# A change to a kernel

A Trainium2 kernel in raw Bass. Each change is traced through the code before it is run; then its result is given, and at the end why.

## The inputs

The reference program's inputs, by name, type and shape:

~~~text
x: float32 [6250, 96]
src: int32 [200000]
dst: int32 [200000]
edge_attr_96: float32 [200000, 96]
L0_gnn_W: float32 [96, 96]
L0_gnn_att_src: float32 [96]
L0_gnn_att_dst: float32 [96]
L0_gnn_bias: float32 [96]
L1_gnn_W_pre: float32 [96, 96]
L1_gnn_b_pre: float32 [96]
L1_gnn_W1: float32 [96, 96]
L1_gnn_b1: float32 [96]
L1_gnn_W2: float32 [96, 96]
L1_gnn_b2: float32 [96]
~~~

## The kernel

This version passes the check below. Parts that the changes do not touch are left out, as marked.

~~~python
from contextlib import ExitStack
import concourse.bass as bass
from concourse import mybir
FP32 = mybir.dt.float32
INT32 = mybir.dt.int32
INT16 = mybir.dt.int16
BF16 = mybir.dt.bfloat16
ALU = mybir.AluOpType
ACT = mybir.ActivationFunctionType
AX = mybir.AxisListType
P = 128
TILES = 8
SLOTS = 5
RING = 3
WIN = 72
SLIM = 40
# ... lines 17 to 19 left out
SLOPE = 0.2
EPS = 1e-5
CB = 4
BOOKED = 5
# ... lines 24 to 29 stand in the diff
    GE = P * TILES
    GROUPS = -(-E // GE)
    ROUNDS = (GROUPS - 1) // SLOTS
    LAST = GROUPS - 1
    LAST_E = E - LAST * GE
    LAST_T = next(t for t in range(1, TILES + 1) if LAST_E % t == 0 and LAST_E // t <= P)
    assert LAST == ROUNDS * SLOTS and LAST_T == TILES // 2
    D1 = D + 1
    D2 = D + 2
# ... lines 39 to 41 left out
    assert LAST_N <= P and CHUNKS % RING == 1
    FULL = N // P
    NP = CHUNKS * CN
    assert NP >= N + WIN
    SLIM_G = SLIM_ROUNDS * SLOTS
    TG = GROUPS - SLIM_G
    TAB_G = (SLIM_G, TG)
    EVEN = TG // 16 * 16
    assert SLIM_G <= TG <= P and 1 < SLIM_ROUNDS < ROUNDS and EVEN < TG - 1
    MB = 3
    MN = MB * P
    MCHUNKS = -(-(FULL + 1 - CB) // MB)
    REST_B = FULL + 1 - MCHUNKS * MB
    assert REST_B == CB == 4
# ... lines 56 to 58 left out
    assert 0 < LAST_P < N - FULL * P
    STORED = 16 * (MCHUNKS + 5)
    DUE = 16
    assert MCHUNKS < DUE
    MAXW = -(-(N - 1) // SLIM)
    BITS = N.bit_length()
    ctx = ExitStack()
    with ctx:
        def sb(name, shape, dt=FP32):
            return ctx.enter_context(nc.sbuf_tensor(name, shape, dt))
        def sem(name):
            return ctx.enter_context(nc.semaphore(name))
        def sems(name, n):
# ... lines 72 to 77 stand in the diff
        acc = sb("acc", [D1, NP])
        x1 = sb("x1", [P, NP // P, D2])
        src_i = sb("src_i", [P, 2, SLOTS, TILES], INT32)
        src_last = sb("src_last", [P, LAST_T], INT32)
        dst_i = sb("dst_i", [P, 2, SLOTS, TILES], INT32)
        rows = sb("rows", [P, SLOTS, TILES * D2])
        attr = sb("attr", [P, SLOTS, TILES * D])
# ... lines 85 to 96 left out
        onehot_x = sb("onehot_x", [P, TILES * WIN])
        no_node = sb("no_node", [P, TILES], INT32)
# ... lines 99 to 119 left out
        rows_next = hot[:, :, :, :].rearrange("p s i e -> p (s i e)").bitcast(FP32)[:, 0:SLOTS * TILES * D2]\
# ... lines 121 to 133 left out
        dsts = attr[0:TG, :, :].rearrange("p s n -> p (s n)")[:, 0:2 * GE].bitcast(INT32)\
            .rearrange("p (k e) -> p k e", k=2)
        score = attr[:, :, :].rearrange("p s n -> p (s n)")[:, 0:SLOTS * TILES * WIN].rearrange("p (u n) -> p u n", u=SLOTS)
        further_other = attr[:, SLOTS - 1, 0:TILES * WIN]
        assert SLOTS * TILES * WIN <= (SLOTS - 1) * TILES * D
        low = sb("low", [TG, 2])
        high = sb("high", [TG, 2])
        steps_i = sb("steps_i", [TG, 2, MAXW], INT32)
        more = sb("more", [TG, 2, MAXW])
        extra = sb("extra", [TG, 2])
        line = sb("line", [1, 2, GROUPS])
        upto = sb("upto", [1, GROUPS])
        run = sb("run", [1, GROUPS])
        win_tab = sb("win_tab", [1, 3, GROUPS + 1], INT32)
        group_no = sb("group_no", [TG, 2], INT32)
        chunk_end = sb("chunk_end", [TG, MCHUNKS], INT32)
# ... lines 150 to 152 left out
        ready = onehot[0:1, :, :].rearrange("p s n -> p (s n)")[:, 0:ROUNDS * MCHUNKS]\
            .rearrange("p (r c) -> p r c", c=MCHUNKS)
        ready_n = sb("ready_n", [1, ROUNDS + 2])
        due_tab = sb("due_tab", [1, ROUNDS + 1], INT32)
# ... lines 157 to 160 left out
        assert max(b - a for a, b in zip(PIECE, PIECE[1:])) <= PART and ERA % HOTS == 0 and HC >= BOOKED * P
        key_i = sb("key_i", [P, NB], INT32)
# ... lines 163 to 167 left out
        assert at_got + BOOKED * D <= 2 * NP
        h32 = node[:, 0:at_tab].rearrange("p (a d) -> p a d", d=D)
        tab = node[:, at_tab:at_src].bitcast(BF16).rearrange("p (a k d) -> p a k d", k=3, d=D)
        src_all = node[:, at_src:at_src16].bitcast(INT32)
        src16 = node[:, at_src16:at_got].bitcast(INT16).rearrange("p (r e) -> p r e", r=3)
        got = node[:, at_got:at_got + BOOKED * D].rearrange("p (u d) -> p u d", d=D)
        pair = ctx.enter_context(nc.psum_tensor("pair", [P, 2, 512], FP32))
        bank = [ctx.enter_context(nc.psum_tensor(f"bank{i}", [P, 512], FP32)) if i not in (3, 4) else pair[:, i - 3, :]
                for i in range(8)]
        AT_LINES, AT_WINDOWS, AT_DUE, AT_SCORE = 5, 6, 8, 10
        assert AT_SCORE < CHUNKS - 1
        parts = [(0, 1), (1, 2), (2, 4), (4, 6), (6, 8), (8, CHUNKS - 1)]
        s_x = sems("s_x", len(parts) + 1)
        s_w0 = sem("s_w0")
        s_last = sem("s_last")
# ... lines 183 to 228 left out
        class Edge:
            def __init__(self, n):
                self.src = sems(f"e{n}_src", SLOTS)
                self.dst = sems(f"e{n}_dst", SLOTS)
                self.attr = sems(f"e{n}_attr", SLOTS)
                self.rows = sems(f"e{n}_rows", SLOTS)
                self.free = sem(f"e{n}_free")
                self.pad = sem(f"e{n}_pad")
                self.acc = sem(f"e{n}_acc")
# ... lines 238 to 258 left out
        g_src = sem("g_src")
# ... lines 260 to 264 left out
        e0, e1 = Edge(0), Edge(1)
        t0, tx = Top("t0"), Top("tx")
        x0_acc, x1_acc = sem("x0_acc"), sem("x1_acc")
        x0_v, x1_v = sem("x0_v"), sem("x1_v")
        e0_far = sem("e0_far")
        e0_part = sem("e0_part")
# ... lines 271 to 276 stand in the diff
        p_src, p_dst = bank[5][:, 0:TILES], bank[5][:, P:P + WIN]
        def p_slope(w, n=TILES):
            return pair[:, 0:n // (TILES // 2), 0:TILES // 2 * w].rearrange("p h (j n) -> p h j n", n=w)
        p_node, p_node2 = bank[6], bank[7]
        p_half, p_half2, p_half3 = (bank[6], bank[7]), (bank[5], bank[2]), (bank[0], bank[1])
        p_line = bank[7][0:1, 0:2 * GROUPS]
        p_begun = bank[7][0:2 * MCHUNKS, 2 * GROUPS:2 * GROUPS + TG]
        p_since = bank[7][0:1, 0:2 * MCHUNKS]
        p_acc1, px_acc1 = bank[6][0:D, MN:MN + WIN], bank[6][0:D, 0:WIN]
# ... lines 286 to 288 left out
        assert SLOTS <= 5 and MN + WIN <= 512
        def place0(u, it):
            return rows_next[:, u, :] if second(it) else rows[:, u, :]
        def rows0(u, it):
            return place0(u, it).rearrange("p (j d) -> p j d", j=TILES)
        def rows1(u):
            return rows[:, u, 0:TILES * D].rearrange("p (j d) -> p j d", j=TILES)
        def tiles_of(g):
            return LAST_T if g is LAST else TILES
        def wide(t, w, n=TILES):
            return t[:, 0:n * w].rearrange("p (j n) -> p j n", j=n)
        def over_tiles(t, w, n=TILES):
            return t[:, None, :].broadcast_to([P, n, w])
        def over_window(t, w, n=TILES):
            return t[:, 0:n, None].broadcast_to([P, n, w])
# ... lines 304 to 307 left out
        def columns(c):
            return bass.ds(c * CN, CN)
        def first(it):
            return isinstance(it, int) and it == 0
        def second(it):
            return isinstance(it, int) and it == 1
        def x_here(eng, c):
            for i, (a, b) in enumerate(parts):
# ... lines 316 to 319 left out
        def groups(eng, body, after_round=None, alone=0):
# ... lines 321 to 327 left out
            with eng.Fori(alone, SLIM_ROUNDS - 1) as it:
                one(it, SLIM, SLIM)
            one(SLIM_ROUNDS - 1, SLIM, WIN)
            with eng.Fori(SLIM_ROUNDS, ROUNDS - 1) as it:
                one(it, WIN, WIN)
            one(ROUNDS - 1, WIN, WIN)
            return body(LAST, ROUNDS, 0, (WIN,))
        def later(g, it, u, k):
            if it is ROUNDS or (it is ROUNDS - 1 and u + k > SLOTS):
                return None
            return g + k, it + (u + k) // SLOTS, (u + k) % SLOTS
        def named(it, u, ws):
            return f"{u}_{ws[0]}_{isinstance(it, int)}_{it is ROUNDS}_{first(it)}_{second(it)}"
        due_regs = {}
        def due_chunks(eng, k):
            return eng.value_load(due_tab[0:1, bass.ds(k, 1)], min_val=0, max_val=(MCHUNKS + 1) * DUE)
        def due(eng, k, body, packed=None):
            if packed is None:
                packed = due_chunks(eng, k)
            with eng.If((packed & (DUE - 1)) > 0):
# ... lines 348 to 352 left out
                with eng.Fori(0, eng.snap(n_reg, min_val=0, max_val=MCHUNKS)):
                    body(eng.snap(chunk_reg, min_val=0, max_val=MCHUNKS - 1))
                    eng.reg_add(chunk_reg, chunk_reg, 1)
        def rest(eng, body, last, packed=None):
            due(eng, ROUNDS, body, packed)
# ... lines 358 to 360 left out
        def nodes(c, blocks):
            return bass.ds(c * MN, blocks * P)
        def every_chunk(*stages):
            for t in range(-max(lead for lead, _ in stages), CHUNKS):
                for lead, body in stages:
# ... lines 366 to 371 stand in the diff
                at = (it % 2) * SLOTS * TILES + u * TILES
                return flat[:, at:at + TILES]
            at = eng.snap((it & 1) * (SLOTS * TILES) + u * TILES, min_val=0, max_val=(2 * SLOTS - 1) * TILES)
            return flat[:, bass.ds(at, TILES)]
        def rounds(eng, body, alone):
            for it in range(alone):
                body(it, it % 2)
            with eng.Fori(alone // 2, (ROUNDS - 1) // 2) as pair:
                for k in range(2):
                    body(pair * 2 + k, k)
            body(ROUNDS - 1, (ROUNDS - 1) % 2)
        assert (ROUNDS - 1) % 2 == 0 and ROUNDS % 2 == 1
# ... lines 384 to 401 stand in the diff
        MARKED = ((0, 1), (2, 3), (4,), (5, 6), (7,))
        FETCHED = ((0, 1), (2, 3), (4,), (5,), (6, 7))
        def piece(c):
            return slice(PIECE[c], PIECE[c + 1])
        class Steps:
            def __init__(self, eng, s, base, most):
                self.eng, self.s, self.base, self.n, self.most = eng, s, base, 0, most
            def step(self, ins):
                self.n += 1
                assert self.n <= self.most
# ... lines 412 to 415 left out
                self.n += 1
                self.eng.sem_inc(self.s, 1)
            def link(self, ins):
                self.step(ins)
# ... lines 420 to 425 stand in the diff
            def indices(u):
                sp.dma_start(src_i[:, 0, u, :], src[u * GE:(u + 1) * GE].rearrange("(p j) -> p j", j=TILES))\
                    .then_inc(e0.src[u], 16)
            def round_of(to, of, it, k, landed, ahead=0):
                sp.dma_start(to[:, k, :, :], of_round(of, it, ahead).rearrange("u (p j) -> p u j", j=TILES))\
                    .then_inc(landed, 16)
            indices(0)
            sp.dma_start(w0x[0:D, 0:D], w0).then_inc(s_w0, 16)
            sp.dma_start(att[:, 0:1], att_src.rearrange("(d a) -> d a", a=1)).then_inc(s_w0, 16)
            sp.dma_start(att[:, 1:2], att_dst.rearrange("(d a) -> d a", a=1)).then_inc(s_w0, 16)
            for i, (a, b) in enumerate(parts[:-1]):
# ... lines 437 to 443 left out
            round_of(dst_i, dst, 0, 0, e0.dst[0])
            sp.wait_ge(e0.src[0], 16)
            round_of(src_i, src, 1, 1, e0.src[0])
# ... lines 447 to 449 left out
            sp.dma_start(w2s[:, :], w2).then_inc(s_w, 16)
            sp.dma_start(b1s[:, :], b1.rearrange("(d a) -> d a", a=1)).then_inc(s_w, 16)
            sp.dma_start(b2s[:, :], b2.rearrange("(d a) -> d a", a=1)).then_inc(s_w, 16)
# ... lines 453 to 459 stand in the diff
                    sp.wait_ge(a_row, c + 1)
                    sp.dma_start(table0[bass.ds(c * CN, CN), :].rearrange("(b p) d -> p b d", p=P),
# ... lines 462 to 472 stand in the diff
                if it is ROUNDS - 1:
                    return
                if first(it):
                    sp.wait_ge(e0.dst[0], 16)
# ... lines 477 to 513 stand in the diff
            def store_end(dram, stored):
                for a, b in ((0, LAST_P), (LAST_P, N - FULL * P)):
                    sp.dma_start(dram[FULL * P + a:FULL * P + b, :], by_block(rowt[:, 0, :])[a:b, REST_B - 1, :])\
                        .then_inc(stored, 16)
            def load_table(c):
# ... lines 519 to 521 left out
                sp.dma_start(h32[:, a:full, :], table1[a * P:full * P, :].rearrange("(a p) d -> p a d", p=P))\
                    .then_inc(landed, 16)
                if full < b:
                    sp.dma_start(h32[0:N - FULL * P, FULL, :], table1[FULL * P:N, :]).then_inc(landed, 16)
            def load1(it, k):
                for u in range(SLOTS):
                    load_attr(it * SLOTS + u, it, u)
                    if u == 0 and not first(it):
                        load_booked_src(it)
                    if first(it) and u == SLOTS - 2:
                        sp.wait_ge(m_g, MCHUNKS + 1)
                        store_half(table1, m_st)
                        sp.wait_ge(m_g, MCHUNKS + 2)
# ... lines 535 to 540 stand in the diff
                    sp.wait_ge(m_st, STORED)
                    for c in range(ERA):
                        load_table(c)
            store_table()
# ... lines 545 to 557 stand in the diff
            store_end(out, f_st)
        @block.gpsimd
        def _(pool):
            pool.memset(ident[:, :], 0.0).then_inc(s_const, 1)
# ... lines 562 to 566 left out
            pool.iota(steps_i[:, 0, :], pattern=[[SLIM, MAXW]], base=SLIM, channel_multiplier=0)
            pool.iota(steps_i[:, 1, :], pattern=[[WIN, MAXW]], base=WIN, channel_multiplier=0).then_inc(s_const, 1)
            pool.iota(key_i[:, :], pattern=[[P, NB]], base=0, channel_multiplier=1)
            pool.iota(iota[:, 0:CN], pattern=[[1, CN]], base=0, channel_multiplier=0).then_inc(s_const, 1)
# ... lines 571 to 581 stand in the diff
                        pool.wait_ge(e0.src[u], 16)
                        for j in range(TILES):
                            row_gather(rows0(u, it)[:, j, 0:D], x, src_i[:, 0, u, j:j + 1], e0.rows[u])
                        continue
                    if u == 0:
                        pool.wait_ge(e0.src[0], 16 * (it + 1))
                        pool.sem_inc(g_go, 1)
                    if second(it):
# ... lines 590 to 592 left out
                        pool.wait_ge(e0.rows[u], 16 * TILES)
                    else:
                        pool.wait_ge(e0.acc, it * SLOTS + u + 1)
                        pool.sem_inc(g_go, 1)
                    for j in range(TILES):
                        row_gather(place0(u, it)[:, j * D2:(j + 1) * D2], table0, src_i[:, k, u, j:j + 1], e0.rows[u])
            def gather1(it, k):
                pool.wait_ge(e1.src[0], 16 * (it + 1))
# ... lines 601 to 615 stand in the diff
                for a, b in ((0, EVEN), (EVEN, n)):
                    act.dma_start(dsts[a:b, k, :],
                                  dst[(k * SLIM_G + a) * GE:(k * SLIM_G + b) * GE].rearrange("(p e) -> p e", e=GE))\
                        .then_inc(s_dsts, 16)
            tail = E - LAST * GE
            rep = 64
            assert (GE - tail) % rep == 0 and tail >= rep
            act.dma_start(dsts[TG - 1:TG, 1, 0:tail], dst[LAST * GE:E].rearrange("(p e) -> p e", p=1))\
                .then_inc(s_dsts, 16)
            act.dma_start(dsts[TG - 1:TG, 1, tail:GE].rearrange("p (a b) -> p a b", b=rep),
                          dst[E - rep:E].rearrange("(p a b) -> p a b", p=1, a=1)
                          .broadcast_to([1, (GE - tail) // rep, rep])).then_inc(s_dsts, 16)
# ... lines 628 to 634 left out
            def turned(c, u, r):
                act.wait_ge(a_t, c + 1)
                act.activation(acc[0:D, columns(c)], bank[6][0:D, :], ACT.Copy).then_inc(a_tc, 1)
# ... lines 638 to 642 left out
            every_chunk((1, turned), (0, columns0))
            act_lo = [act.alloc_register(f"window{u}") for u in range(SLOTS)]
            def away(g, it, u, w):
                first = act.value_load(win_tab[0:1, 0, bass.ds(g, 1)], min_val=0, max_val=(MAXW + 1) << BITS)
# ... lines 647 to 653 stand in the diff
                for j in range(tiles_of(g)):
                    last = act.activation(wide(other, w)[:, j, :], iota[:, bass.ds(lo, w)], ACT.Square,
                                          scale=FAR, bias=far_dst[:, u, j:j + 1])
                last.then_inc(t0.away, 1)
            def given(g, it, u, w):
                lo = act.snap(act_lo[u], min_val=0, max_val=N - 1)
                act.wait_ge(t0.shift, g + 1)
                act.activation(p_dst[:, 0:w], adst[:, bass.ds(lo, w)], ACT.Copy)
                if first(it):
                    act.wait_ge(e0_score, g + 1)
                else:
                    act.wait_ge(e0.rows[u], gathered(g, it))
# ... lines 666 to 670 left out
            def weights(g, it, u, ws):
# ... lines 672 to 677 left out
                further = act.value_load(win_tab[0:1, 1, bass.ds(g, 1)], min_val=0, max_val=MAXW)
                with act.If(further > 0):
                    before = act.value_load(win_tab[0:1, 2, bass.ds(g, 1)], min_val=0, max_val=GROUPS * MAXW)
                    with act.Fori(0, further) as k:
                        act.wait_ge(tx.score, before + k + 1)
                        act.activation(fade_x[:, 0:w], drop[:, 0:w], ACT.Exp)
                        act.activation(onehot_x[:, 0:TILES * w], further_score[:, 0:TILES * w], ACT.Exp).then_inc(tx.w, 1)
# ... lines 685 to 693 left out
            def middle(c, blocks=MB):
# ... lines 695 to 704 left out
                act.activation(x1[:, bass.ds(c * MB, blocks), 0:D], by_block(xs[:, 0, :])[:, 0:blocks, :], ACT.Copy)
# ... lines 706 to 708 left out
                act.activation(acc[0:D, nodes(c, blocks)], colw[0:D, 0, 0:blocks * P], ACT.Copy).then_inc(m_acc, 1)
# ... lines 710 to 714 left out
                store(table1, c, m_st)
            def store(dram, c, stored):
                act.dma_start(dram[bass.ds(c * MN, MN), :].rearrange("(b p) d -> p b d", p=P),
# ... lines 718 to 721 left out
            def middle_last(c):
                table_for(ACT.Tanh, 0)
                for k, (a, b) in enumerate(HALVES):
# ... lines 725 to 733 left out
                for k, (a, b) in enumerate(HALVES):
# ... lines 735 to 737 left out
                for k, (a, b) in enumerate(HALVES):
# ... lines 739 to 743 left out
                store_third(table1, m_st)
                act.wait_ge(m_colw, c + 2)
                act.activation(acc[0:D, nodes(c, REST_B)], colw[0:D, 0, 0:REST_B * P], ACT.Copy).then_inc(m_acc, 1)
                act.activation(x1[:, bass.ds(c * MB, REST_B), 0:D], by_block(xs[:, 0, :]), ACT.Copy)
# ... lines 748 to 792 left out
            def feed(g, it, u):
                here = dst_here(act, it, u)
                act.wait_ge(e1_msg, g + 1)
                act.wait_ge(e1.dst[0], loaded1(it, u))
                act.activation(p_dst1, here, ACT.Copy)
                act.wait_ge(e1.attr[u], loaded1(it, u))
                act.activation(p_attr, attr[:, u, :], ACT.Copy).then_inc(e1_fed, 1)
            def shorten_src(it):
                act.wait_ge(g_src, 16 * (it + 1))
# ... lines 802 to 805 left out
            def ahead(g, it, u, ws):
# ... lines 807 to 820 left out
            act.sem_inc(e1_msg, 1)
# ... lines 822 to 828 left out
        def _(pe):
            pe.wait_ge(s_w0, 16 * 3)
# ... lines 831 to 866 left out
            pe.sem_inc(e0.acc, SLOTS - 1)
            pe.matmul(p_acc0, zeros[:, 0:D1], zeros[:, 0:WIN], start=True, stop=True).then_inc(e0.acc, 1)
# ... lines 869 to 872 left out
            def spread_top(t, n, w, diag, to):
                pe.wait_ge(t.diag, n)
                pe.matmul(to[:, 0:w], ones[0:w, :], diag[0:w, 0:w], start=True, stop=True).then_inc(t.topb, 1)
# ... lines 876 to 880 left out
            def attend(g, it, u, ws):
# ... lines 882 to 884 left out
                further = pe.value_load(win_tab[0:1, 1, bass.ds(g, 1)], min_val=0, max_val=MAXW)
                with pe.If(further > 0):
                    before = pe.value_load(win_tab[0:1, 2, bass.ds(g, 1)], min_val=0, max_val=GROUPS * MAXW)
                    with pe.Fori(0, further) as k:
                        turn_top(tx, before + k + 1)
                        spread_top(tx, before + k + 1, w, further_diag, px_topb)
                        pe.wait_ge(tx.w, before + k + 1)
                        window_sum(px_acc0, onehot_x[:, :], it, u, range(TILES), w).then_inc(x0_acc, 1)
                        pe.wait_ge(x0_v, (before + k + 1) * 11)
                pe.wait_ge(t0.w, g + 2)
                pe.wait_ge(e0.free, g + SLOTS)
                window_sum(p_acc0, onehot[:, u, :], it, u, range(tiles_of(g)), w, tiles_of(g)).then_inc(e0.acc, 1)
# ... lines 897 to 923 left out
            def middle_last(c):
                for k, (a, b) in enumerate(HALVES):
# ... lines 926 to 931 left out
                for k, (a, b) in enumerate(HALVES):
# ... lines 933 to 937 left out
                for k, (a, b) in enumerate(HALVES):
# ... lines 939 to 945 left out
            pe.matmul(p_acc1, zeros[:, 0:D], zeros[:, 0:WIN], start=True, stop=True).then_inc(e1.acc, 1)
            def window1(total, hot, u, counted, w, most=TILES):
                for j in range(most):
                    last = pe.matmul(total[:, 0:w], rows1(u)[:, j, :], wide(hot, w)[:, j, :],
                                     start=j == 0, stop=j == most - 1)
                last.then_inc(counted, 1)
            def fetch(it, c):
                pe.wait_ge(g_hot, it * ERA + c + 1)
                if first(it):
# ... lines 955 to 957 left out
                for i, a in enumerate(range(PIECE[c], PIECE[c + 1])):
                    for t in range(BOOKED):
# ... lines 960 to 962 left out
            def final(c, blocks=MB):
                pe.wait_ge(f_var, c + 1)
                pe.matmul(p_node[0:D, 0:blocks * P], w1s[:, :], acc[0:D, nodes(c, blocks)], start=True, stop=True)\
# ... lines 966 to 974 left out
            def gather_sum(g, it, u, ws):
                w = ws[0]
                if g is LAST:
                    unread(10)
# ... lines 979 to 994 stand in the diff
                    for c in FETCHED[u]:
                        fetch(it, c)
            groups(pe, gather_sum, alone=1)
            left = due_chunks(pe, ROUNDS)
            pe.wait_ge(e1.free, GROUPS + SLOTS)
            def final_last(c):
                for k, half in enumerate(HALVES):
                    if k == 0:
                        pe.wait_ge(f_var, c + 1)
                    pe.matmul(p_half[k][0:D, 0:HALF * P], w1s[:, :],
                              acc[0:D, c * MN + half[0] * P:c * MN + half[1] * P], start=True, stop=True).then_inc(f_y1, 1)
                for k, half in enumerate(HALVES):
# ... lines 1007 to 1009 left out
                for k, (a, b) in enumerate(HALVES):
# ... lines 1011 to 1017 left out
        def _(v):
            v.sem_inc(e0.free, SLOTS - 1)
            v.sem_inc(e1.free, SLOTS - 1)
# ... lines 1021 to 1027 left out
            v.memset(src_last[:, :], 0)
# ... lines 1029 to 1033 left out
            v.memset(rows[:, :, :].rearrange("p s (j d) -> p (s j) d", d=D2)[:, :, D:D1], 1.0)
            v.wait_ge(s_fill, 2)
            v.wait_ge(s_w0, 16 * 3)
# ... lines 1037 to 1047 left out
            def rows_made(c, u, r):
                x_here(v, c)
                chunk = x1[:, bass.ds(c * CB, CB), :]
                v.tensor_tensor(by_block(rowu[:, u, :]), chunk[:, :, 0:D],
                                w0src[:, None, :].broadcast_to([P, CB, D]), ALU.mult).then_inc(a_v, 1)
                v.wait_ge(a_v, c + 1)
                v.tensor_reduce(chunk[:, :, D1], by_block(rowu[:, u, :]), AX.X, ALU.add).then_inc(a_row, 1)
            spare = attr[:, SLOTS - 1, :].rearrange("p (j d) -> p j d", j=TILES)
            def score_column(u):
                v.wait_ge(e0.rows[u], 16 * TILES)
                v.tensor_tensor(spare, rows0(u, 0)[:, :, 0:D], w0src[:, None, :].broadcast_to([P, TILES, D]), ALU.mult)\
# ... lines 1059 to 1061 left out
            def spans():
# ... lines 1063 to 1069 left out
                v.tensor_tensor(more[:, :, :], high[:, :, None].broadcast_to([TG, 2, MAXW]),
                                steps_i[:, :, :], ALU.is_ge).then_inc(s_v, 1)
                v.tensor_tensor(begun[:, :, :], low[:, None, :].broadcast_to([TG, MCHUNKS, 2]),
                                chunk_end[:, :, None].broadcast_to([TG, MCHUNKS, 2]), ALU.is_lt).then_inc(s_v, 1)
                v.wait_ge(s_v, 4)
                v.tensor_tensor(begun[:, :, :], begun[:, :, :], group_no[:, None, :].broadcast_to([TG, MCHUNKS, 2]),
# ... lines 1076 to 1083 left out
            def windows_made():
# ... lines 1085 to 1088 left out
                v.tensor_copy(win_tab[:, 1, 0:GROUPS], line[:, 1, :])
                v.scalar_tensor_tensor(win_tab[:, 0, 0:GROUPS], line[:, 1, :], float(1 << BITS), line[:, 0, :], ALU.mult, ALU.add)
                v.tensor_tensor_scan(upto[:, :], run[:, :], line[:, 1, :], 0.0, ALU.mult, ALU.add).then_inc(s_v, 1)
                v.wait_ge(s_v, 5)
                v.tensor_tensor(win_tab[:, 2, 0:GROUPS], upto[:, :], line[:, 1, :], ALU.subtract).then_inc(s_tab, 1)
            def due_made():
# ... lines 1095 to 1104 left out
                v.tensor_reduce(ready_n[:, 1:ROUNDS + 1], ready[:, :, :], AX.X, ALU.add).then_inc(s_v, 1)
# ... lines 1106 to 1130 left out
            def window(u, name):
# ... lines 1132 to 1139 left out
                further = v.snap(further_reg, True, min_val=0, max_val=MAXW)
# ... lines 1141 to 1177 left out
            def attend(g, it, u, ws):
                w = ws[0]
                lo, further, prev = window(u, "0_" + named(it, u, ws))
# ... lines 1181 to 1199 left out
                v.wait_ge(e0.free, g + SLOTS - 1)
                st.link(v.tensor_tensor(acc[:, before_here], acc[:, before_here], fade[:, (u - 1) % SLOTS, 0:w], ALU.mult))
                v.wait_ge(e0.acc, g + SLOTS)
                v.tensor_tensor(acc[:, before_here], acc[:, before_here], p_acc0[:, 0:w], ALU.add)\
                    .then_inc(e0.free, 1)
# ... lines 1205 to 1208 left out
                with v.If(further > 0):
                    before = v.value_load(win_tab[0:1, 2, bass.ds(g, 1)], min_val=0, max_val=GROUPS * MAXW)
                    v.reg_mov(at_reg, lo)
                    with v.Fori(0, further) as k:
                        v.wait_ge(t0.w, g + 2)
                        v.wait_ge(e0.free, g + SLOTS)
                        v.reg_add(at_reg, at_reg, w)
                        at = v.snap(at_reg, min_val=0, max_val=N - 1)
                        nx = v.snap(before + k, min_val=0, max_val=GROUPS * MAXW)
                        there = bass.ds(at, w)
# ... lines 1219 to 1268 left out
            def middle(c, blocks=MB):
                st = Steps(v, m_v, c * 8, 8)
                v.tensor_copy(colv[:, 0, 0:blocks * P], acc[:, nodes(c, blocks)]).then_inc(m_col, 1)
# ... lines 1272 to 1317 left out
            def middle_due(it):
                v.wait_ge(e0.free, it * SLOTS + 2 * SLOTS - 1)
                due(v, it, middle)
            v.wait_ge(s_w, 16 * 8)
            ahead = Steps(v, e0.v, 0, AHEAD0)
# ... lines 1323 to 1331 left out
            v.wait_ge(e0.acc, GROUPS + SLOTS)
            v.wait_ge(e0.free, GROUPS + SLOTS - 1)
            v.tensor_tensor(acc[:, bass.ds(prev, WIN)], acc[:, bass.ds(prev, WIN)], fade[:, 0, :], ALU.mult).then_inc(s_v, 1)
            v.wait_ge(s_v, 9)
            v.tensor_tensor(acc[:, bass.ds(prev, WIN)], acc[:, bass.ds(prev, WIN)], p_acc0, ALU.add).then_inc(e0.free, 1)
            v.wait_ge(e0.free, GROUPS + SLOTS)
            rest(v, middle, middle_last, left)
            v.memset(h32[:, FULL, :], 0.0)
            v.memset(src_all[:, BOOKED * P:HC], 0).then_inc(h_zero, 1)
# ... lines 1341 to 1365 left out
            def marked(g, it, u, lo, w):
                v.wait_ge(e1_fed, g + 1)
                v.tensor_tensor(wide(onehot[:, u, :], w), over_window(p_dst1, w),
                                over_tiles(iota[:, bass.ds(lo, w)], w), ALU.is_equal).then_inc(e1_hot, 1)
            def multiplied(it, u, tiles):
                v.wait_ge(e1.rows[u], gathered1(it, u))
                return v.tensor_tensor(rows[:, u, 0:tiles * D], rows[:, u, 0:tiles * D], p_attr[:, 0:tiles * D], ALU.mult)
            def multiplied_fetched(it, u):
                v.wait_ge(g_out, it * 2 + (u > 0))
                at = slice((TILES - 1) * D, TILES * D)
                return v.tensor_tensor(rows[:, u, at], got[:, u, :], p_attr[:, at], ALU.mult)
            def added(g, prev, w):
                v.wait_ge(e1.acc, g + 1)
                here = bass.ds(prev, w)
                v.tensor_tensor(acc[0:D, here], acc[0:D, here], p_acc1[:, 0:w], ALU.add).then_inc(e1.free, 1)
            def message(g, it, u, ws):
                w = ws[0]
                lo, further, prev = window(u, "1_" + named(it, u, ws))
                if booked(it, u) and u == 0:
# ... lines 1385 to 1388 left out
                    multiplied_fetched(it, u).then_inc(e1_msg, 1)
                    taken(it, range(1, BOOKED))
                else:
# ... lines 1392 to 1394 left out
                    multiplied(it, u, tiles_of(g) - booked(it, u)).then_inc(e1_msg, 1)
                    added(g, prev, w)
                after = None if g is LAST else load_window(g + 1)
                with v.If(further > 0):
                    before = v.value_load(win_tab[0:1, 2, bass.ds(g, 1)], min_val=0, max_val=GROUPS * MAXW)
                    v.reg_mov(at_reg, lo)
                    with v.Fori(0, further) as k:
                        v.reg_add(at_reg, at_reg, w)
                        at = v.snap(at_reg, min_val=0, max_val=N - 1)
                        v.tensor_tensor(wide(onehot_x, w), over_window(dst_here(v, it, u), w),
                                        over_tiles(iota[:, bass.ds(at, w)], w), ALU.is_equal).then_inc(x1_hot, 1)
                        v.wait_ge(x1_acc, before + k + 1)
                        v.wait_ge(e1.free, g + SLOTS)
                        v.tensor_tensor(acc[0:D, bass.ds(at, w)], acc[0:D, bass.ds(at, w)], px_acc1[:, 0:w], ALU.add)\
                            .then_inc(x1_v, 1)
                        v.wait_ge(x1_v, before + k + 1)
# ... lines 1411 to 1436 left out
            def final_due(it):
                v.wait_ge(e1.free, it * SLOTS + 2 * SLOTS - 1)
# ... lines 1439 to 1442 left out
            v.wait_ge(e1.acc, GROUPS + 1)
            v.wait_ge(e1.free, GROUPS + SLOTS - 1)
            v.tensor_tensor(acc[0:D, bass.ds(prev, WIN)], acc[0:D, bass.ds(prev, WIN)], p_acc1, ALU.add)\
                .then_inc(e1.free, 1)
            v.wait_ge(e1.free, GROUPS + SLOTS)
            def final_last(c):
                st = Steps(v, f_v, c * 7, 9)
                for k, half in enumerate(HALVES):
                    v.wait_ge(f_g2, c + 1 + k)
                    v.tensor_tensor(colv[0:D, 0, cols(half)], colv[0:D, 0, cols(half)],
                                    acc[0:D, c * MN + half[0] * P:c * MN + half[1] * P], ALU.add).then_inc(f_s, 1)
# ... lines 1454 to 1481 left out
~~~

## The check

Each version is built for the chip and then run in the instruction-level simulator with its race detector on. The run must end, and the outputs must be finite and agree with the reference within bounds. A version can fail by a data race, a semaphore race, a deadlock, NaN or inf, wrong values, a read of memory that it has not written, or a refusal by the build. The simulator fills memory that was never written with NaN and refuses most reads of bytes that still belong to an earlier tile.

## Change 1, to the kernel above

~~~diff
--- before.py
+++ after.py
@@ -24,6 +24,7 @@
 PART = 7
 ROW3, ROW3_PITCH = 214, 216
 HOTS = 2
+LAST_ROWS = (128, 128, 64)
 def gnn(nc, x, src, dst, edge_attr, w0, att_src, att_dst, bias0, w_pre, b_pre, w1, b1, w2, b2, out):
     N, D = x.shape
     E = src.shape[0]
@@ -72,6 +73,7 @@
             return [sem(f"{name}{i}") for i in range(n)]
         table0 = nc.dram_tensor("table0", (N, D2), FP32, kind="Internal").ap()
         table1 = nc.dram_tensor("table1", (N, D), FP32, kind="Internal").ap()
+        fetch_src = nc.dram_tensor("fetch_src", (ROUNDS, BOOKED * P), INT32, kind="Internal").ap()
         iota = sb("iota", [P, NP], mybir.dt.int16)
         node = sb("node", [P, 2 * NP])
         adst, peak = node[:, 0:NP], node[:, NP:2 * NP]
@@ -271,6 +273,8 @@
         e0_score = sem("e0_score")
         e1_hot, e1_msg, x1_hot = sem("e1_hot"), sem("e1_msg"), sem("x1_hot")
         e1_fed = sem("e1_fed")
+        g_picked, PICKED = s_w0, 16 * 4
+        assert BOOKED == SLOTS
         p_top, p_topb, p_newp = bank[0][0:WIN, 0:P], bank[1][:, 0:WIN], bank[1][:, P:P + WIN]
         px_topb = bank[1][:, 2 * P:2 * P + WIN]
         p_acc0, px_acc0 = bank[2][0:D1, 0:WIN], bank[2][0:D1, P:P + WIN]
@@ -366,6 +370,8 @@
                     c = t + lead
                     if 0 <= c < CHUNKS:
                         body(c, c % RING, c // RING)
+        def summed(g):
+            return g + 2
         def dst_here(eng, it, u):
             flat = dst_i[:, :, :, :].rearrange("p b u j -> p (b u j)")
             if isinstance(it, int):
@@ -384,18 +390,16 @@
         def of_round(t, it, ahead=0):
             return t[bass.ds((it + ahead) * SLOTS * GE, SLOTS * GE)].rearrange("(u e) -> u e", e=GE)
         def gathered(g, it):
-            return 16 * (TILES * it + (LAST_T if g is LAST else TILES))
+            return 16 * (TILES * it + (len(LAST_ROWS) if g is LAST else TILES))
         def booked(it, u):
             return u < BOOKED and it is not ROUNDS and not first(it)
         def loaded1(it, u):
-            if u >= BOOKED:
-                return 16 * (it + 1)
-            return 32 * ROUNDS if it is ROUNDS else 32 * it + 16
+            return 16 * (it + 1 + (it is ROUNDS))
         def gathered1(it, u):
             if u >= BOOKED:
                 return 16 * TILES * (it + 1)
             if it is ROUNDS:
-                return 16 * ((TILES - 1) * (ROUNDS - 1) + TILES + LAST_T)
+                return 16 * ((TILES - 1) * (ROUNDS - 1) + TILES + len(LAST_ROWS))
             return 16 * ((TILES - 1) * it + TILES)
         def fetching(it):
             return it is not ROUNDS and it is not ROUNDS - 1
@@ -420,6 +424,7 @@
                 self.wait()
             def done(self):
                 assert self.n == self.most
+        assert sum(LAST_ROWS) == LAST_E and len(LAST_ROWS) <= LAST_T
         block = ctx.enter_context(nc.Block())
         @block.sync
         def _(sp):
@@ -453,7 +458,8 @@
             sp.dma_start(w0x[D:D1, 0:D], bias0.rearrange("(a d) -> a d", a=1)).then_inc(s_w, 16)
             sp.wait_ge(s_fill, 2)
             sp.dma_start(acc[D:D1, :].rearrange("o (a b) -> o a b", b=P), ones[0:NP // P, :]).then_inc(s_w, 16)
-            sp.dma_start(src_last[0:LAST_E // LAST_T, :], src[LAST * GE:E].rearrange("(p j) -> p j", j=LAST_T))\
+            sp.dma_start(src_last[:, 0:2], src[LAST * GE:LAST * GE + 2 * P].rearrange("(p j) -> p j", j=2)).then_inc(s_last, 16)
+            sp.dma_start(src_last[0:LAST_E - 2 * P, 2:3], src[LAST * GE + 2 * P:E].rearrange("(p j) -> p j", j=1))\
                 .then_inc(s_last, 16)
             def store_table():
                 with sp.Fori(0, CHUNKS - 1) as c:
@@ -462,11 +468,20 @@
                                  x1[:, bass.ds(c * CB, CB), :]).then_inc(a_st, 16)
                 sp.wait_ge(a_row, CHUNKS)
                 sp.dma_start(table0[(CHUNKS - 1) * CN:N, :], x1[0:LAST_N, (CHUNKS - 1) * CB, :]).then_inc(a_st, 16)
+            def last_pieces(to, of, width):
+                cut = 2 * P
+                for a, b, rows_n, j in ((LAST * GE, LAST * GE + cut, P, 2), (LAST * GE + cut, E, LAST_E - cut, 1)):
+                    at = 0 if j == 2 else 2
+                    there = to[0:rows_n, at * width:(at + j) * width]
+                    if width == 1:
+                        yield there, of[a:b].rearrange("(p j) -> p j", j=j)
+                    else:
+                        yield there, of[a:b, :].rearrange("(p j) d -> p (j d)", j=j)
             def load_last(e):
                 sp.dma_start(dst_i[:, 1, 0, :], no_node[:, :]).then_inc(e.pad, 16)
                 sp.wait_ge(e.pad, 16)
-                sp.dma_start(dst_i[0:LAST_E // LAST_T, 1, 0, 0:LAST_T],
-                             dst[LAST * GE:E].rearrange("(p j) -> p j", j=LAST_T)).then_inc(e.dst[0], 16)
+                for to, of in last_pieces(dst_i[:, 1, 0, :], dst, 1):
+                    sp.dma_start(to, of).then_inc(e.dst[0], 16)
             def load0(it, k):
                 if not first(it):
                     sp.wait_ge(e0.acc, (it + 1) * SLOTS)
@@ -477,37 +492,30 @@
                 round_of(dst_i, dst, it, 1 - k, e0.dst[0], 1)
                 if not first(it):
                     round_of(src_i, src, it, 1 - k, e0.src[0], 1)
+                if second(it):
+                    pick_fetch_src()
+            def pick_fetch_src():
+                sp.dma_start(fetch_src.rearrange("r (e j) -> (r e) j", j=1),
+                             src[0:ROUNDS * SLOTS * GE].rearrange("(e j) -> e j", j=TILES)[:, TILES - 1:TILES],
+                             allow_slow_non_contiguous=True).then_inc(g_picked, 16)
             def load_round1(it, k):
-                near = TILES - 1
-                cut = near * P
                 if first(it):
                     sp.wait_ge(e1.src[0], 16)
                     sp.wait_ge(e1.dst[0], 16)
-                sp.dma_start(src_i[:, 1 - k, :, 0:near], of_round(src, it, 1)[:, 0:cut].rearrange("u (p j) -> p u j", j=near))\
-                    .then_inc(e1.src[0], 16)
-                sp.dma_start(dst_i[:, 1 - k, :, 0:near], of_round(dst, it, 1)[:, 0:cut].rearrange("u (p j) -> p u j", j=near))\
-                    .then_inc(e1.dst[0], 16)
-                sp.dma_start(dst_i[:, 1 - k, :, near:TILES], of_round(dst, it, 1)[:, cut:GE].rearrange("u (p j) -> p u j", j=1),
-                             allow_slow_non_contiguous=True)\
-                    .then_inc(e1.dst[0], 16)
+                round_of(src_i, src, it, 1 - k, e1.src[0], 1)
+                round_of(dst_i, dst, it, 1 - k, e1.dst[0], 1)
             def load_attr(g, it, u):
-                cut = P * (TILES - 1)
-                sp.wait_ge(e1.free, g + 1)
                 if first(it):
-                    sp.dma_start(attr[:, u, :], edge_attr[bass.ds(g * GE, GE), :].rearrange("(p j) d -> p (j d)", j=TILES))\
-                        .then_inc(e1.attr[u], 16)
-                    return
-                sp.dma_start(attr[:, u, 0:(TILES - 1) * D],
-                             edge_attr[bass.ds(g * GE, cut), :].rearrange("(p j) d -> p (j d)", j=TILES - 1))\
-                    .then_inc(e1.attr[u], 16)
-                sp.dma_start(attr[:, u, (TILES - 1) * D:TILES * D], edge_attr[bass.ds(g * GE + cut, P), :])\
+                    sp.wait_ge(e1.free, g + 1)
+                else:
+                    sp.wait_ge(e1.acc, summed(g - SLOTS))
+                sp.dma_start(attr[:, u, :], edge_attr[bass.ds(g * GE, GE), :].rearrange("(p j) d -> p (j d)", j=TILES))\
                     .then_inc(e1.attr[u], 16)
             def load_booked_src(it):
                 sp.wait_ge(g_src16, it + 1)
                 ahead = 0 if it is ROUNDS - 1 else 1
-                far = of_round(src, it, ahead)[:, P * (TILES - 1):GE].rearrange("(o u) e -> o u e", o=1)
-                sp.dma_start(src_all[:, 0:BOOKED * P].rearrange("p (u e) -> p u e", e=P),
-                             far.broadcast_to([P, SLOTS, P])).then_inc(g_src, 16)
+                sp.dma_start(src_all[:, 0:BOOKED * P],
+                             fetch_src[bass.ds(it + ahead, 1), :].broadcast_to([P, BOOKED * P])).then_inc(g_src, 16)
             def store_half(dram, stored):
                 sp.dma_start(dram[MCHUNKS * MN:MCHUNKS * MN + HALF * P, :].rearrange("(b p) d -> p b d", p=P),
                              by_block(rowt[:, 0, :])[:, 0:HALF, :]).then_inc(stored, 16)
@@ -535,6 +543,8 @@
                         store_end(table1, m_st)
                         load_booked_src(it)
                 if it is not ROUNDS - 1:
+                    if not first(it):
+                        sp.wait_ge(e1.free, (it + 1) * SLOTS)
                     load_round1(it, k)
                 if first(it):
                     sp.wait_ge(h_zero, 1)
@@ -545,13 +555,14 @@
             rounds(sp, load0, alone=2)
             load_last(e0)
             sp.wait_ge(e0.free, GROUPS + SLOTS)
+            sp.wait_ge(g_picked, PICKED)
             round_of(src_i, src, 0, 0, e1.src[0])
             round_of(dst_i, dst, 0, 0, e1.dst[0])
             rounds(sp, load1, alone=2)
-            sp.wait_ge(e1.free, LAST + 1)
+            sp.wait_ge(e1.acc, summed(LAST - SLOTS))
             load_last(e1)
-            sp.dma_start(attr[0:LAST_E // LAST_T, 0, 0:LAST_T * D],
-                         edge_attr[LAST * GE:E, :].rearrange("(p j) d -> p (j d)", j=LAST_T)).then_inc(e1.attr[0], 16)
+            for to, of in last_pieces(attr[:, 0, :], edge_attr, D):
+                sp.dma_start(to, of).then_inc(e1.attr[0], 16)
             sp.wait_ge(f_o, MCHUNKS + 1)
             store_half(out, f_st)
             sp.wait_ge(f_o, MCHUNKS + 2)
@@ -571,11 +582,11 @@
             pool.wait_ge(s_const, 4)
             def row_gather(to, table, at, landed):
                 pool.indirect_dma_start(to, None, table, bass.IndirectOffsetOnAxis(ap=at, axis=0)).then_inc(landed, 16)
-            def gather_last(e, free, table, width):
-                pool.wait_ge(s_last, 16)
-                pool.wait_ge(free, LAST + 1)
-                for j in range(LAST_T):
-                    row_gather(rows[:, 0, j * width:(j + 1) * width], table, src_last[:, j:j + 1], e.rows[0])
+            def gather_last(e, table, width):
+                pool.wait_ge(s_last, 32)
+                pool.wait_ge(e.acc, LAST + 1 if e is e0 else summed(LAST - SLOTS))
+                for j, n in enumerate(LAST_ROWS):
+                    row_gather(rows[0:n, 0, j * width:(j + 1) * width], table, src_last[0:n, j:j + 1], e.rows[0])
             def gather0(it, k):
                 for u in range(SLOTS):
                     if first(it):
@@ -601,15 +612,15 @@
                 pool.sem_inc(g_go, 1)
                 for u in range(SLOTS):
                     if not first(it):
-                        pool.wait_ge(e1.free, it * SLOTS + u + 1)
+                        pool.wait_ge(e1.acc, summed(it * SLOTS + u - SLOTS))
                         pool.sem_inc(g_go, 1)
                     for j in range(TILES - booked(it, u)):
                         row_gather(rows[:, u, j * D:(j + 1) * D], table1, src_i[:, k, u, j:j + 1], e1.rows[u])
             rounds(pool, gather0, alone=2)
-            gather_last(e0, e0.acc, table0, D2)
+            gather_last(e0, table0, D2)
             pool.wait_ge(m_st, STORED)
             rounds(pool, gather1, alone=2)
-            gather_last(e1, e1.free, table1, D)
+            gather_last(e1, table1, D)
         @block.scalar
         def _(act):
             for k, n in ((0, TG), (1, TG - 1)):
@@ -647,7 +658,7 @@
                 act.reg_alu(act_lo[u], first, (1 << BITS) - 1, ALU.bitwise_and)
                 lo = act.snap(act_lo[u], min_val=0, max_val=N - 1)
                 here = dst_here(act, it, u)
-                act.wait_ge(e0.dst[0], 16 * (it + 1))
+                act.wait_ge(e0.dst[0], 16 * (it + 1 + (it is ROUNDS)))
                 act.activation(far_dst[:, u, :], here, ACT.Copy, scale=-FAR).then_inc(e0_far, 1)
                 act.wait_ge(e0_far, g + 1)
                 act.wait_ge(t0.shift, g + 1)
@@ -979,16 +990,17 @@
                 elif it is ROUNDS - 1 and u == SLOTS - 1:
                     pe.wait_ge(g_out, (ROUNDS - 1) * 2 + 1)
                     unread(12)
+                further = pe.value_load(win_tab[0:1, 1, bass.ds(g, 1)], min_val=0, max_val=MAXW)
+                with pe.If(further > 0):
+                    before = pe.value_load(win_tab[0:1, 2, bass.ds(g, 1)], min_val=0, max_val=GROUPS * MAXW)
+                    with pe.Fori(0, further) as k:
+                        pe.wait_ge(e1_msg, g + 2)
+                        pe.wait_ge(x1_hot, before + k + 1)
+                        window1(px_acc1, onehot_x[:, :], u, x1_acc, w)
                 pe.wait_ge(e1_hot, g + 1)
                 pe.wait_ge(e1_msg, g + 2)
                 pe.wait_ge(e1.free, g + SLOTS)
                 window1(p_acc1, onehot[:, u, :], u, e1.acc, w, tiles_of(g))
-                further = pe.value_load(win_tab[0:1, 1, bass.ds(g, 1)], min_val=0, max_val=MAXW)
-                with pe.If(further > 0):
-                    before = pe.value_load(win_tab[0:1, 2, bass.ds(g, 1)], min_val=0, max_val=GROUPS * MAXW)
-                    with pe.Fori(0, further) as k:
-                        pe.wait_ge(x1_hot, before + k + 1)
-                        window1(px_acc1, onehot_x[:, :], u, x1_acc, w)
                 if u == SLOTS - 1:
                     due(pe, it, final)
                 if fetching(it):
~~~

### Trace

1. Hunks in order.
 - `LAST_ROWS = (128, 128, 64)` gives the last group's row counts.
 - `fetch_src` is a new DRAM tensor of ROUNDS x 640 int32.
 - `g_picked, PICKED = s_w0, 16 * 4` reuses a semaphore.
 - `summed(g)` returns g + 2, used on `e1.acc`.
 - `gathered`, `loaded1` and `gathered1` get new counts.
 - An assert on LAST_ROWS is added.
 - `src_last` is loaded in two DMAs.
 - `last_pieces` and `load_last` split `dst_i[:, 1, 0, :]` and, later, `attr[:, 0, :]`.
 - `pick_fetch_src` fills `fetch_src`; `load_round1`, `load_attr` and `load_booked_src` move to one layout.
 - `load1` gains an `e1.free` wait, and the tail of SP gains a `g_picked` wait.
 - `gather_last` and `gather1` wait on `e1.acc` instead of `e1.free`.
 - ACT `away` waits for one more 16 at the last group.
 - PE `gather_sum` runs the further windows (`px_acc1`) before the main one (`p_acc1`).

2. Shapes of the last group. The sum of LAST_ROWS makes LAST_E 320. The smallest t dividing 320 with 320 // t <= 128 is 4, so LAST_T is 4 and `len(LAST_ROWS) <= LAST_T` holds. The pieces are 256 edges as [128, 2] and 64 edges as [64, 1]. `src_last[:, 0:2]` and `src_last[0:64, 2:3]` match columns 0, 1 and rows 0:64 of column 2 in `dst_i` and `attr`. `gather_last` takes rows 128, 128, 64 in the same columns. The edge order agrees across all four.

3. Are unwritten rows read? Tile 3 and rows 64 to 127 of tile 2 in `rows[:, 0]` are no longer gathered for the last group. They hold slot 0 data from round ROUNDS - 1, which is finite, as does `attr`. Their dst is filled from `no_node` before the pieces land (`sp.wait_ge(e.pad, 16)`), so the layer 1 one-hot is zero there. Layer 0 masking rests on partly omitted code, with finite inputs. Nothing unwritten appears.

4. Counts. `e1.dst[0]` receives one 16 from the first `round_of`, ROUNDS - 1 from `load_round1`, and two from `load_last`: 16 * (ROUNDS + 2). `loaded1` at it = ROUNDS gives that. `e1.attr[0]` receives ROUNDS loads plus two pieces, the same total. `e0.dst[0]` likewise fits `away`'s `it + 1 + (it is ROUNDS)`. `e1.rows[0]` receives 8, then 7 per round for ROUNDS - 1 rounds, then 3, which matches `gathered1`. `s_last` gets 32 and 32 is awaited.

5. `s_w0` reuse. Three DMAs bring 48, the pick brings 64. Could the pick satisfy `wait_ge(s_w0, 16 * 3)` early? It is issued in `load0` at it = 1, after `sp.wait_ge(e0.acc, (it + 1) * SLOTS)` = 10. PE's initial e0.acc increments total 5 and come after its own `s_w0` wait. The rest need groups whose `e0.free` comes from DVE after its `s_w0` wait. Both printed waits have been passed by then. Other waits on it, if any, are left out.

6. `fetch_src` contents. The column is `TILES - 1` of `(e j)` with j = 8, so element r * 640 + u * 128 + p is edge (r * 5 + u) * 1024 + p * 8 + 7. That is tile 7 under `"(p j) d -> p (j d)"`, now the layout of `attr`, `dst_i` and `src_i`. `load_booked_src` takes row it + 1, or ROUNDS - 1 at the end. Its first read follows `sp.wait_ge(g_picked, PICKED)`, which is full completion. The DRAM write and read are ordered.

7. Is `e1.acc` enough for reuse of `rows` and `attr`? PE gives 1 from the zero matmul and one per main window, so group g's finish is g + 2 = `summed(g)`. For slot 0 in round 2, g = 10, the wait is `summed(5)` = 7: the main window of group 5 is done. That window waited `e1_msg` 7, hence DVE's product and ACT's copy of `attr`. Further windows of group 5 also read `rows`, but now precede the main one on PE, where matmuls complete in program order. The reuse is ordered.

8. `load_round1` overwrites `dst_i[:, 1 - k]`, which DVE's further loop reads through `dst_here`. The added `e1.free >= (it + 1) * SLOTS` means `added` of group it * 5 is done (free is g + 5 after group g), which lies after all of round it - 1 on DVE. This restores the wait that `load_attr` lost. For `load_last`, `summed(LAST - SLOTS)` implies `message` of group (ROUNDS - 1) * 5 was reached, past round ROUNDS - 2, the previous user of half 1.

9. PE order, first direction. `px_acc1` is `bank[6][0:D, 0:WIN]` and `p_acc1` is `bank[6][0:D, MN:MN + WIN]`: columns 0:72 and 384:456 of one bank, same partitions. Now the further window starts before the `e1.free` wait. Can it overlap DVE's `added(g)` reading `p_acc1`? It waits `x1_hot`, which DVE raises on an instruction issued after `added` in its strict FIFO. That direction is held.

10. PE order, second direction. Take group g with further = 1, before = b.
 - DVE: `multiplied` raises `e1_msg` to g + 2; `added` raises `e1.free` to g + 5; the one-hot raises `x1_hot` to b + 1; then `v.wait_ge(x1_acc, b + 1)` and the `tensor_tensor` that reads `px_acc1`, raising `x1_v`.
 - PE: the further window raises `x1_acc` to b + 1. Next come `e1_hot` g + 1, `e1_msg` g + 2, `e1.free` g + 5, then `window1(p_acc1, ...)`.

Does any of those three waits follow DVE's read of `px_acc1`? `e1_msg` and `e1.free` were raised before the further loop. `e1_hot` g + 1 comes from `marked(g)`, which reads `p_dst1`; the next `feed` overwrites that after `e1_msg` g + 2, so `marked(g)` must precede it. All three are already met.

So PE writes columns 384:456 of bank 6 while DVE reads columns 0:72 of the same bank and quadrants. The Trainium skill's PSUM page says a TensorE write and a VectorE read in one bank × quadrant collide even on disjoint columns, and that guarding must be by bank.

11. Was this closed before? Formerly the main window came first; the next PE window waited for `e1.free` g + 6, raised by `added(g + 1)`, after DVE's read. Layer 0, with further first, holds PE by `pe.wait_ge(x0_v, (before + k + 1) * 11)`. Layer 1 has no PE wait on `x1_v`. With two trips, trip 1 is held by `x1_hot` b + 2; only the last trip is open.

12. Deadlock check: the further window needs `e1_msg` g + 2 and `x1_hot`, both raised by DVE without needing group g's main window. `added(g)` waits g + 1, the previous group. No cycle.

13. Weighing: counts, layouts and slot reuse close. The open place is bank 6 in layer 1, on any group with `further > 0`; whether the data has one is not shown. When it does, PE's main matmul starts right behind `x1_acc`, just when DVE starts its read. Values would stay right in the simulator, so the forecast is a PSUM bank conflict reported as a race; a pass remains possible if no group needs a further window.

Verdict before the run: it fails with a data race (chance of passing: 36 in 100).

### Result

The version passed the check.

## Why change 1 passed

A near version failed with a data race:

~~~text
RaceCondition: Single-core race (core 0)
READ(rows) without proper synchronization with prior op WRITE(rows) that updates e0_rows0 to 5008, but this READ only waited on e0_rows0 >= 4992. The prior op is SDMA packets on SWDGE queue 0 (qPoolDynamic) engines 0,1,2,3,4,5,6,7,8,9,10,11,12,13,14,15 (#1560 on engine 0).
Prior Instruction I-1082 :  PL DMACopy out=[dt.float32@rows_set:[[3920, 128], [1, 98]]] in=[dt.float32@table0_set:[[98, 6250], [1, 98]], dt.int32@src_last_set:[[4, 128], [1, 1]], R[Pool_last_index_1080]] queue=qPoolDynamic mode=Copy oob_is_err=True cce_op=AluOpType.bypass single_packet=False ant_dge_precooked=False  update:S[e0_rows0]+=16
[cut]
~~~

From that version to this one:

~~~diff
--- before.py
+++ after.py
@@ -544,4 +544,6 @@
                         load_booked_src(it)
                 if it is not ROUNDS - 1:
+                    if not first(it):
+                        sp.wait_ge(e1.free, (it + 1) * SLOTS)
                     load_round1(it, k)
                 if first(it):
@@ -583,5 +585,5 @@
             def gather_last(e, table, width):
                 pool.wait_ge(s_last, 32)
-                pool.wait_ge(e.acc, summed(LAST - SLOTS))
+                pool.wait_ge(e.acc, LAST + 1 if e is e0 else summed(LAST - SLOTS))
                 for j, n in enumerate(LAST_ROWS):
                     row_gather(rows[0:n, 0, j * width:(j + 1) * width], table, src_last[0:n, j:j + 1], e.rows[0])
@@ -992,6 +994,6 @@
                 with pe.If(further > 0):
                     before = pe.value_load(win_tab[0:1, 2, bass.ds(g, 1)], min_val=0, max_val=GROUPS * MAXW)
-                    pe.wait_ge(e1_msg, g + 2)
                     with pe.Fori(0, further) as k:
+                        pe.wait_ge(e1_msg, g + 2)
                         pe.wait_ge(x1_hot, before + k + 1)
                         window1(px_acc1, onehot_x[:, :], u, x1_acc, w)
~~~

The place most easily broken is `gather_last`, which serves both layers and now waits on `e.acc` in each, because the two `acc` semaphores start differently. For `e1.acc` the printed start is one zero matmul, so group h ends at h + 2, which is `summed(h)`. For `e0.acc` it is `pe.sem_inc(e0.acc, SLOTS - 1)` plus the zero matmul, 5 in all, so group h ends at h + 6.

Slot 0 was last used by group LAST - 5, which `window_sum` finishes at `e0.acc` = LAST + 1. The line `LAST + 1 if e is e0 else summed(LAST - SLOTS)` waits for exactly that; before the change it was also `LAST + 1`.

The near version used `summed(LAST - SLOTS)`, LAST - 3, for both. On `e0.acc` that means only that group LAST - 9 was done, four groups short. Its message fits: the write is a gather from `table0` through `src_last`, raising `e0_rows0` to 5008, against a read that waited for 4992 = 16 * 8 * 39. That is the count of slot 0's last full round, and 5008 is the first of the three last gathers. The message does not print the reading instruction; it is likely a layer 0 read of group LAST - 5. The rule, that a buffer is refilled only after its last reader finishes, is settled by the code's counts and the message.

The trace in hindsight. Step 13 made the forecast wrong: it took the order found in step 10, PE writing `p_acc1` beside DVE reading `px_acc1`, as a failure of this check. The printed order is as traced, and the passing version still has it. The PSUM page makes two engines in one bank × quadrant a collision on the chip. But the columns are 0:72 and 384:456, and step 13 itself conceded that no `further > 0` group was shown. The run reported nothing; whether such a group ran, or the detector ignores disjoint columns, the pass does not say. On the chip: not run.

Step 7 asked only whether `e1.acc` suffices. No step tested `gather_last`'s wait for `e0`, though step 5 had already counted the start of 5. Setting LAST - 5 into h + 6 would have closed it at LAST + 1. Step 13's claim that slot reuse closes was thus unproven for layer 0.

To carry over. When one helper comes to wait on the semaphores of two layers, recount each semaphore from its own initial increments and test the threshold against the last reader of the reused slot. Keep a chip hazard apart from a forecast of what the checker reports.
